# A change to a kernel

A Trainium2 kernel in raw Bass. Each change is traced through the code before it is run; then its result is given, and at the end why.

## The inputs

The reference program's inputs, by name, type and shape:

~~~text
x: float32 [3125, 256]
src: int32 [50000]
dst: int32 [50000]
L0_gnn_W: float32 [256, 256]
L0_gnn_att_src: float32 [4, 64]
L0_gnn_att_dst: float32 [4, 64]
L0_gnn_bias: float32 [256]
L0_mix_Wqkv: float32 [768, 256]
L0_mix_bqkv: float32 [768]
L0_mix_Wproj: float32 [256, 256]
L0_mix_bproj: float32 [256]
L0_mix_temperature: float32 [1, 8, 1, 1]
L0_ffn_Wg: float32 [8, 256]
L0_ffn_bg: float32 [8]
L0_ffn_W1: float32 [8, 1024, 256]
L0_ffn_b1: float32 [8, 1024]
L0_ffn_W2: float32 [8, 256, 1024]
L0_ffn_b2: float32 [8, 256]
~~~

## The kernel

This version passes the check below. Parts that the changes do not touch are left out, as marked.

~~~python
from contextlib import ExitStack, contextmanager
import concourse.bass as bass
from concourse import mybir
F32 = mybir.dt.float32
I32 = mybir.dt.int32
U32 = mybir.dt.uint32
BF16 = mybir.dt.bfloat16
U8 = mybir.dt.uint8
ALU = mybir.AluOpType
ACT = mybir.ActivationFunctionType
X = mybir.AxisListType.X
ds = bass.ds
P = 128
# ... lines 14 to 16 left out
GH, GD = 4, 64
MH, MD = 8, 32
NE, HID = 8, 1024
NT = -(-N // P)
TAIL = N - (NT - 1) * P
NP = NT * P
KD = D // P
HC = HID // P
AH = 2 * GH
# ... lines 26 to 32 left out
EP = 392
EPAD = EP * P
GE = 256
NG = EPAD // GE
NS = NG + NT - 1
TE = GE // P
NSP = 2 * P
SB = 2
# ... lines 41 to 48 stand in the diff
BIG = 1e30
TOPK = 2
JB = 4
# ... lines 52 to 59 left out
        self.eng, self.sem, self.n, self.i, self.per, self.k = eng, sem, 0, None, 0, 0
# ... lines 61 to 99 left out
def gps_layer(nc, x, src, dst, wcat, wgt, att_src, att_dst, gbias, bqkv, wpt, bproj, temp,
# ... lines 101 to 104 left out
    def sem(name):
        return ctx.enter_context(nc.semaphore(name))
    def dram(name, shape, dt=F32):
        return nc.dram_tensor(name, shape, dt, kind="Internal").ap()
    def ap(t, off, pairs):
        return bass.AP(t.tensor, t.offset + off, pairs)
    def rows(t, n, w, off=0):
        return ap(t, off, [[0, n], [1, w]])
    with ctx:
# ... lines 114 to 116 left out
        LC = NT // LW
        assert LC * LW == NT
        h_d = dram("h_d", [NP, D])
# ... lines 120 to 126 stand in the diff
        scr_d = dram("scr_d", [NG, GE * GH])
        dl_d = dram("dl_d", [NSP, GE], BF16)
        xn_d = dram("xn_d", [NP + P, D])
        AW = 32000
        GW = 4164
        arena = sb("arena", [P, AW + GW])
        res = sb("res", [P, NT, D])
        acc = sb("acc", [P, NT * ACOL])
        identf = sb("identf", [P, P])
# ... lines 136 to 139 left out
        iota_p = sb("iota_p", [P, 1])
        nas = sb("nas", [P, NT, AH])
        small = sb("small", [P, 612])
        A = arena[:, :]
        G = arena[:, AW:AW + GW]
        C = acc[:, :]
        S = small[:, :]
        def view(base, off, words, pat=None, **kw):
            v = base[:, off:off + words]
            return v.rearrange(pat, **kw) if pat else v
        AP0 = KD * NP
        W0 = AP0 + 11008
        RG0 = W0 + 2304
        OH0 = RG0 + NBUF * SB * TE * ACOL
        WM0 = OH0 + OB * SB * TE * P
        DL0 = WM0 + NS * TE * AH
        G20 = DL0 + 2560
# ... lines 157 to 161 left out
        wh_s = view(C, 0, KD * HX, "p (k n) -> p k n", k=KD)
        wgt_s = view(C, 528, KD * D, "p (k n) -> p k n", k=KD)
        xn = [view(C, 1040 + u * D, D) for u in range(XB)]
        CB = 8
        below = [view(C, 2064 + u * EP, EP) for u in range(CB)]
# ... lines 167 to 171 left out
        phi = [view(A, AP0 + g * HF, HF, "p (h f) -> p h f", h=QC) for g in range(KD)]
        XE = 3
        ext = [view(A, AP0 + 4096 + u * MH * EW, MH * EW, "p (h c) -> p h c", h=MH) for u in range(XE)]
        o = AP0 + 4096 + XE * MH * EW
# ... lines 176 to 184 left out
        zsq = [view(A, AP0 + u * QC * BW, QC * BW, "p (h n) -> p h n", h=QC) for u in range(2)]
        o = AP0 + 2 * QC * BW
        ftc = [view(A, AP0 + g * 512, 512) for g in range(KD)]
        lcb = view(A, AP0 + 1024, 4 * P)
# ... lines 189 to 209 left out
        nodes = sb("nodes", [P, 1])
        gb = [view(A, RG0 + u * SB * TE * ACOL, SB * TE * ACOL, "p (k c) -> p k c", c=ACOL) for u in range(NBUF)]
        oh = [view(A, OH0 + u * SB * TE * P, SB * TE * P, "p (k v) -> p k v", v=P) for u in range(OB)]
# ... lines 213 to 220 stand in the diff
        W2 = NE * KD * HID
        WEND = W2 + NE * HC * D
        W1P = 4
        assert KD * NP % W1P == 0 and (RG0 - KD * NP) % W1P == 0 and (WEND - RG0) % W1P == 0
# ... lines 225 to 234 left out
        FOFF = RG0
        FP = 2 * GH
        FM = 2 * JB
        NQ = P // JB
        EF = 328
        EI = EP - EF
        NM = EF * FP
        NHI = 112
        LB = 4
        lob = [view(A, AP0 + u * NM // 2, NM // 2).bitcast(BF16) for u in range(LB)]
        hib = [view(A, AP0 + LB * NM // 2 + u * NM // 4, NM // 4).bitcast(U8) for u in range(LB)]
        mskd = [view(A, FOFF + u * EF, EF) for u in range(FM)]
        o = FOFF + FM * EF
        HW = NS * TE * AH // HX
        HL = min(2560 // HX, NT - HW)
        hrow = [view(A, WM0 + u * HX, HX) for u in range(HW)] + [view(A, DL0 + u * HX, HX) for u in range(HL)]
# ... lines 251 to 259 left out
        part_i = view(A, o, EP).bitcast(I32)
        src_i = view(A, o + EP, EP).bitcast(I32)
        lo_b = view(A, o + 2 * EP, EP // 2).bitcast(BF16)
        hi_b = view(A, o + 2 * EP + 200, EP // 4).bitcast(U8)
        o += 2 * EP + 300
        fst = [view(A, o + u * EF, EF) for u in range(2)]
        o += 2 * EF
# ... lines 267 to 273 left out
        assert o <= RG0 + (NBUF - 2) * SB * TE * ACOL and LB * (NM // 2 + NM // 4) <= 9408
        QO = AP0 + 9408
# ... lines 276 to 283 left out
        sco = view(A, WM0, EP * GH, "p (h e) -> p h e", h=GH)
        scot = view(A, WM0 + EP * GH, EP * GH, "p (e h) -> p e h", h=GH)
        pn = [sb(f"pn{c}", [P, MD]) for c in range(NQC)]
        pn16 = sb("pn16", [P, MD])
# ... lines 288 to 296 stand in the diff
        fsrc = view(C, 5336, 2 * GE, "p (u w) -> p u w", u=2)
        fdl = view(C, 5848, 2 * GE, "p (u w) -> p u w", u=2)
        fdlb = view(C, 4312, GE).bitcast(BF16).rearrange("p (u w) -> p u w", u=2)
        sl_max = view(C, 0, 2 * GE * (GH + 1), "p (u w c) -> p u w c", u=2, c=GH + 1)
        sl_sco = view(C, 2744, 2 * GE * GH, "p (u w c) -> p u w c", u=2, c=GH)
        FL = 4800
        flag = view(C, FL, NS * TE)
        tables = sb("tables", [P, 2 * NS * TE])[:, :]
        dsc_i = view(tables, 0, EP).bitcast(I32)
        dsc = view(tables, EP, EP)
        tsrc = view(tables, 0, NS * TE).bitcast(I32)
        tdl = view(tables, NS * TE, NS * TE)
        dslot = view(A, RG0 + (NBUF - 2) * SB * TE * ACOL, NS * 12 // 2).bitcast(BF16).rearrange("p (q h s) -> p q h s", h=GH, q=3)
        adT = view(A, AP0 + 9472, GH * P)
        tselT = view(A, AP0 + 9984, 2 * P)
        tsel = view(A, AP0 + 10240, 2 * NT, "p (u t) -> p u t", u=2)
        dres = view(A, AP0 + 10292, 2 * NS, "p (h s) -> p h s", h=2)
        ts_row = sb("ts_row", [1, NSP], I32)
        ej_row = ts_row[:, 0:P]
        ps = ctx.enter_context(nc.psum_tensor("ps", [P, 8, 512], F32))
        psf = ps[:, :, :].rearrange("p b w -> p (b w)")
        SLOT_AT = (0, 9, 17)
        CHAIN = 24
        LOCAL = 40
# ... lines 321 to 333 stand in the diff
        def edges(step):
# ... lines 335 to 342 stand in the diff
            n = max(0, 2 * (r - KD) + slot)
            return min(n, NT)
        def width(b):
# ... lines 346 to 351 left out
        v_step, a_step, g_step, p_step = sem("vector_steps"), sem("scalar_steps"), sem("gpsimd_steps"), sem("tensor_steps")
# ... lines 353 to 364 left out
        s_hst = sem("h_rows_stored")
# ... lines 366 to 368 left out
        s_nrm = sem("norms")
        s_prep = sem("score_fetch_inputs")
        s_lod = sem("source_parts_stored")
        s_lol = [sem(f"source_parts_loaded{u}") for u in range(LB)]
# ... lines 373 to 376 left out
        s_fe = sem("score_rows_in_sbuf")
        s_scd = sem("score_rows_stored")
        s_scl = sem("edge_scores_loaded")
# ... lines 380 to 411 left out
        s_slg = sem("slot_rows_gathered")
        s_slf = sem("slot_rows_converted")
        s_slt = sem("slot_rows_transposed")
# ... lines 415 to 422 stand in the diff
        s_dv = sem("destination_scores_read")
        s_wl = sem("log_weights")
        s_we = sem("weights")
# ... lines 426 to 453 left out
        assert NBUF == 2 * JB
# ... lines 455 to 475 left out
        s_slw = sem("slot_values_placed")
        s_dpu = sem("local_onehots_used")
# ... lines 478 to 546 left out
        xn2 = view(C, 0, NT * D, "p (t c) -> p t c", t=NT)
        lo1 = [view(C, k * NT * P, NT * P, "p (t r) -> p t r", t=NT) for k in range(2)]
        resf = res[:, :, :].rearrange("p t c -> p (t c)")
        slotv = [resf[:, k * NT * 2 * NJ:(k + 1) * NT * 2 * NJ].rearrange("p (t v j) -> p t v j", t=NT, v=2) for k in range(2)]
        xfT = [view(C, u * D, D, "p (k n) -> p k n", k=KD) for u in range(2)]
        XF = 2 * JB
        xf = [view(C, 512 + u * D, D) for u in range(JB)] + [view(G, 1000 + NE * D + u * D, D) for u in range(XF - JB)]
        assert 1000 + NE * D + (XF - JB) * D <= GW and NJ % XF == 0
        HH = HID // 2
        EO = 512 + JB * D
        w1c = [view(C, EO + u * KD * HH, KD * HH, "p (k n) -> p k n", k=KD) for u in range(2)]
        hT = [view(C, EO + 2048 + u * HID, HID, "p (c n) -> p c n", c=HC) for u in range(2)]
        ys = [view(C, EO + 4096 + u * D, D) for u in range(2)]
# ... lines 560 to 578 left out
        def _(sp):
# ... lines 580 to 584 left out
            full = E // EP
            def load_edges(t, v, done):
                for a, b in ((0, full - full % 16), (full - full % 16, full)):
                    sp.dma_start(v[a:b, :], t[a * EP:b * EP].rearrange("(p e) -> p e", e=EP)).then_inc(done, 16)
                sp.dma_start(v[full:full + 1, 0:E - full * EP],
                             t[full * EP:E].rearrange("(a e) -> a e", a=1)).then_inc(done, 16)
            sp.wait_ge(s_epad, 1)
# ... lines 592 to 611 stand in the diff
            sp.dma_start(dst_d.rearrange("g w -> (g w)").rearrange("(p e) -> p e", e=EP), dsc_i).then_inc(s_edst, 16)
            def load_parts(m):
                u = m % LB
                if m >= LB:
# ... lines 616 to 622 stand in the diff
            sp.dma_start(bqk_s, rows(bqkv, P, 2 * D)).then_inc(s_w, 16)
            sp.dma_start(bv_s, rows(bqkv, P, D, 2 * D)).then_inc(s_w, 16)
            sp.dma_start(tempb, rows(temp, P, MH)).then_inc(s_w, 16)
            for t in range(NT):
                sp.wait_ge(s_hrow, t + 1)
                sp.dma_start(h_d[t * P:(t + 1) * P, :], hrow[t][:, 0:D]).then_inc(s_hst, 16)
            for m in range(LB, NQ // 2):
# ... lines 630 to 634 left out
                if m % 4 == 2 and m > 2:
                    store_scores(m // 4 - 1)
                if m == 7:
                    sp.wait_ge(s_hst, 16 * NT)
# ... lines 639 to 656 stand in the diff
            sp.dma_start(wpt_s, wpt).then_inc(s_wpt, 16)
            sp.dma_start(bgb, rows(bg, P, NE)).then_inc(s_gw, 16)
            sp.dma_start(wg_s, wg).then_inc(s_gw, 16)
            sp.dma_start(b1_s[:, :], b1).then_inc(s_w2, 16)
            sp.wait_ge(s_hst, 16 * NT)
# ... lines 662 to 674 left out
            load_weights(KD * NP, RG0, W1P)
            sp.wait_ge(s_accd, NS)
            load_weights(RG0, WEND, W1P)
# ... lines 678 to 695 left out
        def _(pool):
# ... lines 697 to 699 left out
            pool.memset(identf[:, :], 0.0)
            st(pool.memset(onesf[:, :], 1.0))
            pool.affine_select(out=identf[:, :], in_=identf[:, :], compare_op=ALU.not_equal, fill=1.0,
# ... lines 703 to 707 left out
            pool.iota(iota_p[:, :], pattern=[[0, 1]], base=0, channel_multiplier=1,
# ... lines 709 to 726 left out
            def gather_scores(a, z):
                for g in range(a, z):
                    pool.indirect_dma_start(gat[:, g, :], None, asr_d,
                                            bass.IndirectOffsetOnAxis(gi[:, g:g + 1], 0)).then_inc(s_ga, 16)
# ... lines 731 to 735 left out
            for u in range(2):
                idx = bass.IndirectOffsetOnAxis(gs_i[:, u:u + 1], 0)
                pool.indirect_dma_start(sl_src[:, u, :], None, src_d, idx).then_inc(s_slg, 16)
# ... lines 739 to 745 stand in the diff
                if b >= NBUF:
                    pool.wait_ge(s_agg, SB * (b - NBUF + 1))
                for k in range(SB * TE):
                    j = b * SB * TE + k
                    pool.indirect_dma_start(gb[u][:, k, 0:D], None, h_d,
                                            bass.IndirectOffsetOnAxis(tsrc[:, j:j + 1], 0)).then_inc(s_gg[u], 16)
            pool.wait_ge(s_sh, 1)
            pool.wait_ge(s_mxd, 16)
            for u in range(2):
                idx = bass.IndirectOffsetOnAxis(gs_i[:, u:u + 1], 0)
# ... lines 756 to 758 left out
            for u in range(2):
                idx = bass.IndirectOffsetOnAxis(gs_i[:, u:u + 1], 0)
                pool.indirect_dma_start(sl_max[:, u].rearrange("p w c -> p (w c)"), None, max_d, idx).then_inc(s_slg, 16)
            pool.wait_ge(s_dpu, NL)
# ... lines 763 to 778 left out
            def load_tokens(j):
                if j >= XF:
                    pool.wait_ge(s_ft, j - XF + 1)
                pool.indirect_dma_start(xf[j % XF], None, xn_d,
                                        bass.IndirectOffsetOnAxis(pidx[:, j:j + 1], 0)).then_inc(s_fx[j % XF], 16)
            def add_results(j):
# ... lines 785 to 787 left out
                pool.indirect_dma_start(out, bass.IndirectOffsetOnAxis(pidx[:, j:j + 1], 0),
# ... lines 789 to 799 left out
        def _(act):
# ... lines 801 to 843 left out
                    act.wait_ge(s_below, t - CB + 1)
                A_.activation(below[t % CB], dsc, ACT.Sign, bias=edge0[:, t:t + 1], scale=-1.0, accum_out=cnt[:, t:t + 1])\
                  .then_inc(s_below, 1)
# ... lines 847 to 865 stand in the diff
                    act.wait_ge(s_agg, SB * (b - NBUF + 1))
                m = b * SB * TE
                A_.copy(gb[u][:, :, D:ACOL], wm[:, m:m + SB * TE, :])
            def scaled_messages(b):
# ... lines 870 to 872 left out
                for k in range(0 if b < early else KA, SB * TE):
# ... lines 874 to 881 left out
            def squares(t):
                u = t % 2
                act.wait_ge(s_prv, t + 1)
                if t:
                    act.wait_ge(s_ss, t)
                A_.activation(qksq, qk[u], ACT.Square).then_inc(s_sq, 1)
            def norms(t):
                u = t % 2
                act.wait_ge(s_ss, t + 1)
                if t >= 2:
                    act.wait_ge(s_qn, t - 1)
                A_.activation(rn[u], ssq[u], ACT.Sqrt).then_inc(s_nrm, 1)
            def wrap(t):
                u = t % XE
                act.wait_ge(s_qn, t + 1)
                A_.copy(ext[u][:, :, 2 * MD + 1:EW], ext[u][:, :, MD + 1:MD + 1 + SQ]).then_inc(s_kx, 1)
            def windows(t):
                act.wait_ge(s_kx, t + 1)
                if t:
                    act.wait_ge(s_phi, KD * t)
                else:
                    act.wait_ge(s_dv, NL // 2)
                A_.copy(kwin, ext[t % XE][:, :, MD + 1:EW]).then_inc(s_kp, 1)
# ... lines 905 to 911 left out
            def q_out(t):
                act.wait_ge(s_qt, t + 1)
                A_.copy(qT[:, :, t * P:(t + 1) * P], ps[:, 4, D:2 * D].rearrange("p (g n) -> p g n", g=KD)).then_inc(s_qtc, 1)
# ... lines 915 to 921 stand in the diff
                    A_.copy(w[:, k % 2, o:o + GH, :], v).then_inc(s_slw, 1)
# ... lines 923 to 933 stand in the diff
                slot_words(p, u, k)
# ... lines 935 to 940 stand in the diff
            act.wait_ge(s_slg, 16 * 8)
            A_.copy(C[:, 0:FL].rearrange("p (n c) -> p n c", n=20), under(zrow[:, 0:FL // 20], 20)).then_inc(s_accz, 1)
            q = (NT * ACOL - FL - NS * TE) // 8
            A_.copy(C[:, FL + NS * TE:].rearrange("p (n c) -> p n c", n=8), under(zrow[:, 0:q], 8)).then_inc(s_accz, 1)
            for i, q in enumerate((slice(0, HALF), slice(HALF, NS * TE))):
# ... lines 946 to 952 stand in the diff
                if 0 <= t - 3 < NT:
                    own_squares(t - 3)
                edge_columns(edges(step)[0:1])
                if 0 <= t - 1 < NT:
                    norms(t - 1)
                edge_columns(edges(step)[1:])
                if 0 <= t - 2 < NT:
                    windows(t - 2)
                if t < NT:
                    squares(t)
                if 0 <= t - 2 < NT:
                    q_out(t - 2)
            for step in range(S_T, S_A):
                edge_columns(edges(step))
# ... lines 967 to 985 left out
            for n in range(ZR + 1):
                if n < ZR:
                    squares_of_sums(n)
                edge_columns(edges(S_A + n))
# ... lines 990 to 1027 left out
        def _(pe):
            MM, TR = nc.tensor.matmul, nc.tensor.transpose
# ... lines 1030 to 1033 left out
            for k in range(KD):
                for c in range(KD):
                    last = MM(ps[:, 7, k * AH:(k + 1) * AH], wgt_s[:, c, k * P:(k + 1) * P], att_s[:, c, :],
# ... lines 1037 to 1080 left out
            def collect(i):
                q, k = i // FP, i % FP
                pe.wait_ge(s_fm, (i + 1) * JB)
                if k == 0 and q >= 2:
                    pe.wait_ge(s_fe, q - 1)
# ... lines 1086 to 1115 left out
            for i in range(NQ + 1):
                if i < NQ:
# ... lines 1118 to 1120 left out
                if i == CHAIN // JB - 1:
                    pe.wait_ge(s_below, NT)
                    MM(ps[:, 5, 256:288], onesf[:, :], cnt, start=True, stop=True).then_inc(s_side, 1)
# ... lines 1124 to 1128 left out
            def aggregate(b):
# ... lines 1130 to 1132 left out
                for s in range(SB):
                    if b:
                        pe.wait_ge(s_accd, SB * (b - 1) + s + 1)
                    for k in range(TE):
                        m = s * TE + k
                        last = MM(ps[:, 6 + s, 0:ACOL], oh[b % OB][:, m, :], gb[u][:, m, :],
# ... lines 1139 to 1144 left out
            def project(t):
                if t:
                    pe.wait_ge(s_prv, t)
                if t >= 3:
                    pe.wait_ge(s_qtc, t - 2)
                for o_, s in ((ps[:, 3, :], slice(0, 2 * D)), (ps[:, 4, 0:D], slice(2 * D, 3 * D))):
                    for k in range(KD):
                        last = MM(o_, xT[:, k, t * P:(t + 1) * P], wq_s[:, k, s], start=(k == 0), stop=(k == KD - 1))
                last.then_inc(s_prj, 1)
            def sums(t, groups=range(KD)):
# ... lines 1155 to 1157 left out
                for g in groups:
                    pe.wait_ge(s_ksq, KD * t + g + 1)
                    pe.wait_ge(s_phi, KD * t + g + 1)
                    for h in range(QC):
                        MM(ps[h * MD:(h + 1) * MD, g, :], vb[t % VB][0:n, (g * QC + h) * MD:(g * QC + h + 1) * MD],
                           phi[g][0:n, h, :], start=(t == 0), **kw)
                    for h in range(QC):
                        MM(ps[h * MD:(h + 1) * MD, 2, g * P:g * P + 2 * MD + 1],
                           vb[t % VB][0:n, (g * QC + h) * MD:(g * QC + h + 1) * MD], e_[0:n, g * QC + h, 0:2 * MD + 1],
                           start=(t == 0 and g == 0), **kw)
                    for h in range(QC):
                        last = MM(ps[h * MD:(h + 1) * MD, 2, g * P + 2 * MD + 1:g * P + 3 * MD + 2],
                                  e_[0:n, g * QC + h, MD + 1:2 * MD + 1], e_[0:n, g * QC + h, MD:2 * MD + 1], start=False, **kw)
                    last.then_inc(s_kv, 1)
            def q_T(t):
                u = t % 2
                if t + 2 < NT:
                    pe.wait_ge(s_prv, t + 3)
                elif t:
                    pe.wait_ge(s_qtc, t)
                pe.wait_ge(s_qn, t + 1)
                for g in range(KD):
                    last = TR(ps[:, 4, D + g * P:D + (g + 1) * P], qn[u][:, g * QC:(g + 1) * QC, :].rearrange("p h c -> p (h c)"),
                              identf[:, :])
                last.then_inc(s_qt, 1)
            def row_maxima():
                pe.wait_ge(s_sh, 1)
                pe.wait_ge(s_fe, 4)
                for q in range(2):
                    last = TR(ps[0:GH, 6, q * P:(q + 1) * P], chv[:, q, :], identf[:, :])
                last.then_inc(s_tr, 1)
            def carries():
                pe.wait_ge(s_sh, 2)
                for q, v in enumerate((links[0:GH, 0, :], links[0:GH, 2, :], heads_of[0:GH, 2, :])):
                    last = TR(ps[:, 6, 3 * P + q * GH:3 * P + (q + 1) * GH], v, identf[0:GH, 0:GH])
                last.then_inc(s_tr, 1)
            def local_scores(m):
                i = m // 2
                if m == 2:
                    pe.wait_ge(s_fe, 4)
                if m % 2 == 0 and i >= 2:
                    pe.wait_ge(s_dv, i - 1)
                pe.wait_ge(s_oht, m + 1)
                for s in range(LS):
# ... lines 1202 to 1208 stand in the diff
            def slot_words(p, u, k):
                if p >= 2:
                    pe.wait_ge(s_slw, p - 1)
                elif p == 0:
                    pe.wait_ge(s_b7, 1)
                for c in range(4 if k < 4 else TE):
                    if k < 2:
                        v = sl_max[:, u, k * P:(k + 1) * P, c]
                    elif k < 4:
# ... lines 1218 to 1227 stand in the diff
            carries()
            for m in range(2 * LOC_B, 2 * LOC_C):
                local_scores(m)
# ... lines 1231 to 1246 stand in the diff
                if 3 <= t < NT + 3:
                    sums(t - 3, (1,))
                if 0 <= t - 2 < NT:
                    q_T(t - 2)
                edge_sums(edges(step)[1:])
                if t < NT - 1:
                    project(t + 1)
            edge_sums(edges(S_T))
            pe.wait_ge(s_kvc, 1)
            pe.wait_ge(s_qtc, NT)
            for g in range(KD):
                for c in range(NQC):
                    last = TR(ps[:, 3 + g, c * P:(c + 1) * P], ftc[g][:, c * P:(c + 1) * P], identf[:, :])
            for c in range(2 * KD):
                last = TR(ps[:, 5, c * P:(c + 1) * P], lcb[:, c * P:(c + 1) * P], identf[:, :])
            last.then_inc(s_cft, 1)
            edge_sums(edges(S_T + 1))
            pe.wait_ge(s_kvc, 2)
            for g in range(KD):
                for c in range(NQC):
                    MM(ps[0:MD, 0, g * P:(g + 1) * P], pn[c][:, :], coef[g][:, c * P:(c + 1) * P], start=(c == 0), stop=False)
                last = MM(ps[0:MD, 0, g * P:(g + 1) * P], pn16[:, :], cf16[g], start=False, stop=True)
            last.then_inc(s_cft, 1)
            edge_sums(edges(S_T + 2))
            pe.wait_ge(s_kvc, 3)
            pe.wait_ge(s_wpt, 16)
            edge_sums(edges(S_T + 3))
            def mix_out(m):
                b, j = m // (BW // P), m % (BW // P)
                pe.wait_ge(s_yT, KD * (b + 1))
                for g in range(KD):
                    last = MM(ps[:, 5, 0:D], yT[b % 2][:, g, j * P:(j + 1) * P], wpt_s[:, g, :],
                              start=(g == 0), stop=(g == KD - 1))
                last.then_inc(s_mo, 1)
            def gram_products(r):
# ... lines 1282 to 1286 left out
                MM(ps[:, 5, 0:w], gram[g], qT[:, g, b * BW:b * BW + w], start=True, stop=True).then_inc(s_t, 1)
            def half_shifts(r):
# ... lines 1289 to 1291 left out
                MM(ps[:, 5, 0:w], pair16[:, :], qT[:, g, b * BW:b * BW + w], start=True, stop=True).then_inc(s_z16, 1)
            def denominators(r):
                w = width(r // KD)
                pe.wait_ge(s_z16s, r + 1)
                MM(ps[:, 5, 0:w], blocks[:, :], tq[r % 2][:, 0:w], start=True, stop=True).then_inc(s_dn, 1)
            def pair_sums(n):
# ... lines 1298 to 1300 left out
                for half in range(2):
                    if n:
                        pe.wait_ge(s_zs, 2 * n - 1 + half)
                    for h in (2 * half, 2 * half + 1):
                        last = MM(ps[:, h, 0:w], pairf[h * MD:(h + 1) * MD, c, :], qT[h * MD:(h + 1) * MD, g, b * BW:b * BW + w],
                                  start=True, stop=True)
                    last.then_inc(s_z, 1)
            def use(n):
# ... lines 1309 to 1314 left out
                for h in range(QC):
                    last = MM(ps[h * MD:(h + 1) * MD, 4, 0:w], coef[g][:, c * P + h * MD:c * P + (h + 1) * MD],
# ... lines 1317 to 1320 left out
                MM(ps[:, 4, 0:w], lin[g], qT[:, g, b * BW:b * BW + w], start=False, stop=False, skip_group_check=True)
                pe.wait_ge(s_z16s, r + 1)
                MM(ps[:, 4, 0:w], cf16[g], z16[:, 0:w], start=False, stop=True, skip_group_check=True).then_inc(s_y, 1)
            for n in range(ZR + 1):
# ... lines 1325 to 1332 left out
                edge_sums(edges(S_A + n))
# ... lines 1334 to 1362 left out
            MM(ps[:, 1, 0:NX], onesf[:, :], msum.rearrange("p t e -> p (t e)"), start=True, stop=True).then_inc(s_pre, 1)
            pe.wait_ge(s_sel, 3)
            MM(ps[0:1, 2, 0:P], ejc, identf[:, :], start=True, stop=True).then_inc(s_pre, 1)
# ... lines 1366 to 1405 left out
        def _(dve):
# ... lines 1407 to 1464 left out
            def source_parts():
# ... lines 1466 to 1471 left out
                V.tensor_copy(hi_b, part_i).then_inc(s_prep, 1)
# ... lines 1473 to 1488 left out
            st(V.tensor_copy(sl_p[:, 0:1], iota_p[:, :]))
            def low_onehots(m):
                dve.wait_ge(s_lol[m % LB], 32 * (m // LB) + 32)
                V.tensor_scalar(lob[m % LB], lob[m % LB], iota_p[:, 0:1], None, ALU.is_equal).then_inc(s_ohl, 1)
# ... lines 1493 to 1496 left out
            V.tensor_copy(pn[0][0:MD, :], identf[0:MD, 0:MD]).then_inc(s_pairb, 1)
# ... lines 1498 to 1508 left out
            def slot_tables():
                a, z = slice(0, NT), slice(1, NT + 1)
                dve.wait_ge(s_side, 1)
                st(V.tensor_scalar(offs, ps[:, 5, 256:288], 0.5, float(P * EP // 2), ALU.mult, ALU.add))
                st(V.memset(offs[:, NT:NT + 1], float(E)))
                st(V.tensor_copy(tint, offs))
                st(V.tensor_scalar(tint, tint, GE.bit_length() - 1, None, ALU.logical_shift_right))
                st(V.tensor_copy(fo, tint))
                st(V.tensor_scalar(tint, offs, float(GE - 1), None, ALU.add))
                st(V.tensor_scalar(tint, tint, GE.bit_length() - 1, None, ALU.logical_shift_right))
# ... lines 1519 to 1526 left out
                st(V.tensor_scalar(sl_p[:, 1:2], iota_p[:, :], float(P), None, ALU.add))
# ... lines 1528 to 1530 left out
                for u in range(2):
                    st(V.scalar_tensor_tensor(half32[:, a], iota_f[:, a], ts_p[:, u:u + 1], dif[:, a],
                                              ALU.is_equal, ALU.mult, accum_out=gs_p[:, u:u + 1]))
# ... lines 1534 to 1538 left out
                V.tensor_scalar(ends[0], dsc, dsc[:, 0:1], -BIG, ALU.not_equal, ALU.mult)
                V.tensor_scalar(ends[1], dsc, dsc[:, EP - 1:EP], -BIG, ALU.not_equal, ALU.mult)
                V.memset(fadd[:, 0:1], 0.0)
                V.memset(badd[:, EP - 1:EP], 0.0)
                V.tensor_copy(chv[:, 1, :], ap(dsc, EP - 1, [list(dsc.ap[0]), [0, GH]]))
                V.tensor_copy(chv[:, 2, :], ap(dsc, 0, [list(dsc.ap[0]), [0, GH]]))
                st(V.tensor_tensor(fadd[:, 1:EP], dsc[:, 1:EP], dsc[:, 0:EP - 1], ALU.is_equal))
                st(V.tensor_scalar(fadd[:, 1:EP], fadd[:, 1:EP], -1.0, BIG, ALU.add, ALU.mult))
                st(V.tensor_copy(badd[:, 0:EP - 1], fadd[:, 1:EP]))
                for u in range(2):
                    V.tensor_scalar(tsel[:, u, :], iota_f[:, 0:NT], ts_p[:, u:u + 1], None, ALU.is_equal)
# ... lines 1550 to 1557 left out
            R4, R5, R7 = (heads_of[0:GH, q, :] for q in range(3))
            n1 = P - 1
            def side(k):
                dve.wait_ge(s_side, k + 2)
                if k == 0:
                    V.tensor_copy(ts_row[:, :], ps[0:1, 5, 0:NSP]).then_inc(s_sided, 1)
                if k == 1:
# ... lines 1565 to 1570 stand in the diff
                    V.memset(M2, 0.0)
                    V.memset(R7, 0.0)
                    st(V.tensor_copy(heads_of[0:GH, 0:2, :], ps[0:GH, 5, 2 * P:4 * P].rearrange("p (q n) -> p q n", n=P)))
                    V.tensor_tensor(M0[:, 1:P], last_[:, 1:P], last_[:, 0:n1], ALU.is_equal)
                    V.tensor_tensor(M1[:, 1:P], first_[:, 1:P], last_[:, 0:n1], ALU.is_equal)
                    V.tensor_tensor(M2[:, 0:n1], first_[:, 0:n1], first_[:, 1:P], ALU.is_equal)
                    st(V.tensor_tensor(R7[:, 0:n1], last_[:, 0:n1], first_[:, 1:P], ALU.is_equal))
# ... lines 1578 to 1595 left out
            for n in range(P):
                m = n // FP
                if n % FP == 1 and m + 1 < P // FP:
# ... lines 1599 to 1603 left out
                if n % JB == 2 and n // JB - 1 in SIDE:
                    side(SIDE.index(n // JB - 1))
                dve.wait_ge(s_fp, n + 1)
                if n >= FM:
                    dve.wait_ge(s_fq, n // JB - 1)
                e = n % FP
                V.scalar_tensor_tensor(mskd[n % FM][0:NT * GH, :], hib[m % LB][0:NT * GH, e * EF:(e + 1) * EF], hi_of[0:NT * GH, 0:1],
                                       ps[0:NT * GH, n % 5, 0:EF], ALU.is_equal, ALU.mult).then_inc(s_fm, 1)
# ... lines 1612 to 1614 left out
            def heads(t):
                u = t % 2
                dve.wait_ge(s_prj, t + 1)
                if t >= VB:
                    dve.wait_ge(s_kv, KD * (t - VB + 1))
                V.tensor_tensor(vb[t % VB], ps[:, 4, 0:D], bv_s, ALU.add)
                if t >= 2:
                    dve.wait_ge(s_qn, t - 1)
                V.tensor_tensor(qk[u].rearrange("p h c -> p (h c)"), ps[:, 3, :], bqk_s, ALU.add).then_inc(s_prv, 1)
            def norms_a(t):
                dve.wait_ge(s_nrm, t + 1)
                return st.mark(V.reciprocal(rn[t % 2], rn[t % 2]))
            def squares_a(t):
                dve.wait_ge(s_sq, t + 1)
                return st.mark(V.tensor_reduce(ssq[t % 2], qksq, X, ALU.add))
            def norms_b(t, done):
                u = t % 2
                dve.wait_ge(v_step, done)
                return st.mark(V.tensor_tensor(rn[u][:, 0:MH], rn[u][:, 0:MH], tempb, ALU.mult))
            def squares_b(t, done):
                u = t % 2
                dve.wait_ge(v_step, done)
                V.tensor_tensor(ssq[u], ssq[u], ssmin, ALU.max).then_inc(s_ss, 1)
            def unit(t, done):
                u, x_ = t % 2, t % XE
                if t >= XE:
                    dve.wait_ge(s_kv, KD * (t - XE + 1))
                V.tensor_tensor(ext[x_][:, :, MD + 1:2 * MD + 1], qk[u][:, MH:2 * MH, :], over(rn[u][:, MH:2 * MH], MD), ALU.mult)
                dve.wait_ge(v_step, done)
                if t >= 2:
                    dve.wait_ge(s_qt, t - 1)
                V.tensor_tensor(qn[u], qk[u][:, 0:MH, :], over(rn[u][:, 0:MH], MD), ALU.mult).then_inc(s_qn, 1)
# ... lines 1647 to 1666 left out
            def edge_batches(batches):
                for b in batches:
# ... lines 1669 to 1674 left out
                    ins = V.tensor_tensor(oh[b % OB], under(iota_f[:, :], SB * TE), over(tdl[:, m:m + SB * TE], P), ALU.is_equal)
                    if b < early:
# ... lines 1677 to 1679 left out
                    if b >= early:
# ... lines 1681 to 1683 left out
            def edge_maxima():
                dve.wait_ge(s_scl, 16 * 4 * JB + 1)
                dve.wait_ge(s_dlst, 32)
                for h in range(GH):
                    ins = V.tensor_tensor_scan(fwd[:, :, h], fadd, sco[:, h, :], -BIG, ALU.add, ALU.max)
# ... lines 1689 to 1692 left out
                V.tensor_copy(chv[:, 0, :], mx5[:, EP - 1, 0:GH])
# ... lines 1694 to 1700 left out
            def carried_maxima():
# ... lines 1702 to 1704 left out
                V.tensor_scalar(mx5[:, EP - 1, GH:GH + 1], cin[:, 2, 0:1], -1.0, 1.0, ALU.mult, ALU.add)
                for q in range(2):
                    for h in range(GH):
                        ins = V.scalar_tensor_tensor(mx5[:, :, h], ends[q], cin[:, q, h:h + 1], mx5[:, :, h], ALU.add, ALU.max)
                    if q == 0:
# ... lines 1710 to 1717 stand in the diff
                V.tensor_reduce(dv[:, i * n:(i + 1) * n, :].rearrange("p m h -> p (m h)"),
                                ps[:, 5 + i % 2 * 2, 0:n * 12].rearrange("p (k q) -> p k q", q=3), X, ALU.add).then_inc(s_dv, 1)
            halves = (slice(0, HALF), slice(HALF, NS * TE))
            def score_logits(q):
                w0 = wm[:, q, 0:GH]
                st(V.tensor_tensor(w0, w0, dv[:, q, :], ALU.add))
                return V.scalar_tensor_tensor(w0, w0, 0.2, w0, ALU.mult, ALU.max)
            def log_weights(q):
                w0, w1, d = wm[:, q, 0:GH], wm[:, q, GH:AH], dv[:, q, :]
                st(V.tensor_tensor(d, d, w1, ALU.add))
# ... lines 1728 to 1741 stand in the diff
            for i in range(LOC_A):
                local_values(i)
            row_maxima()
            for m in range(2 * LOC_B, 2 * LOC_C):
                local_onehots(m)
# ... lines 1747 to 1771 stand in the diff
                    done = norms_b(t - 2, done)
                    unit(t - 2, done)
                if 0 <= t - 3 < NT:
                    pairs(t - 3, 0)
                if 0 <= t - 1 < NT:
                    summed = squares_a(t - 1)
                    squares_b(t - 1, summed)
                edge_batches(edges(step)[0:1])
                if 0 <= t - 3 < NT:
                    pairs(t - 3, 1)
                if t < NT:
                    heads(t)
                edge_batches(edges(step)[1:])
# ... lines 1785 to 1798 left out
            edge_batches(edges(S_T))
# ... lines 1800 to 1803 left out
            edge_batches(edges(S_T + 1))
# ... lines 1805 to 1809 left out
            edge_batches(edges(S_T + 2))
            edge_batches(edges(S_T + 3))
# ... lines 1812 to 1833 left out
            for n in range(ZR + 1):
                r, c = n // NQC, n % NQC
                edge_batches(edges(S_A + n))
# ... lines 1837 to 2003 left out
def kernel(**inputs):
# ... lines 2005 to 2008 left out
    def chunks(w):
# ... lines 2010 to 2033 left out
~~~

## The check

Each version is built for the chip and then run in the instruction-level simulator with its race detector on. The run must end, and the outputs must be finite and agree with the reference within bounds. A version can fail by a data race, a semaphore race, a deadlock, NaN or inf, wrong values, a read of memory that it has not written, or a refusal by the build. The simulator fills memory that was never written with NaN and refuses most reads of bytes that still belong to an earlier tile.

## Change 1, to the kernel above

~~~diff
--- before.py
+++ after.py
@@ -41,8 +41,8 @@
 NBT = NS // SB
 NBUF, OB = 8, 3
 KA = 2
-EN, ED = 17, 16
-ER = 2
+CN, CD = 3, 2
+EN, ED = 67, 56
 assert NS % SB == 0 and NG * GE == EPAD
 ACOL = D + 2 * GH
 PAD_DST = 4096
@@ -120,7 +120,7 @@
         lo_d = dram("lo_d", [328 * P], BF16)
         hi_d = dram("hi_d", [328 * P], U8)
         asr_d = dram("asr_d", [P * NT, GH])
-        sc_d = dram("sc_d", [P, GH, 328])
+        sc_d = dram("sc_d", [4, P, 328])
         src_d = dram("src_d", [NG, GE], I32)
         dst_d = dram("dst_d", [NG, GE], I32)
         max_d = dram("max_d", [NG, GE * (GH + 1)])
@@ -213,8 +213,10 @@
         wm = view(A, WM0, NS * TE * AH, "p (m c) -> p m c", c=AH)
         LS = 10
         NL = NS // LS
-        DB = 6
-        dlb = [view(A, o_, 1280).bitcast(BF16) for o_ in (DL0, DL0 + 1280, RG0, RG0 + 1280, RG0 + 2560, RG0 + 3840)]
+        dlb = [view(b_, o_, 1280).bitcast(BF16) for b_, o_ in
+               ((A, DL0), (A, DL0 + 1280), (C, 0), (C, 2744), (A, RG0), (A, RG0 + 1280), (A, RG0 + 2560), (A, RG0 + 3840))]
+        dl_of = [m if m < 4 else (4, 5, 6, 7, 0, 1)[(m - 4) % 6] for m in range(NL)]
+        dl_use = [dl_of[:m].count(dl_of[m]) for m in range(NL)]
         assert NL * LS == NS and LS * GE // 2 == 1280 and 4 * 1280 <= (NBUF - 2) * SB * TE * ACOL
         w1_s = view(A, 0, NE * KD * HID, "p (e k n) -> p e k n", e=NE, k=KD)
         w2_s = view(A, NE * KD * HID, NE * HC * D, "p (e c n) -> p e c n", e=NE, c=HC)
@@ -288,9 +290,9 @@
         mx5 = view(C, 0, EP * (GH + 1), "p (e h) -> p e h", h=GH + 1)
         fadd = view(C, 1960, EP)
         badd = view(C, 2352, EP)
-        ends = [view(A, AP0 + 7872 + u * EP, EP) for u in range(2)]
+        ends = [view(A, RG0 + 7656 + u * EP, EP) for u in range(2)]
         links = view(A, OH0 + 908, 4 * P, "p (q n) -> p q n", n=P)
-        heads_of = view(A, AP0 + 8656, 3 * P, "p (q n) -> p q n", n=P)
+        heads_of = view(A, WM0 + 2 * EP * GH, 3 * P, "p (q n) -> p q n", n=P)
         fwd = view(C, 2744, EP * GH, "p (e h) -> p e h", h=GH)
         sl_src = view(C, 5336, 2 * GE, "p (u w) -> p u w", u=2).bitcast(I32)
         sl_dst = view(C, 5848, 2 * GE, "p (u w) -> p u w", u=2).bitcast(I32)
@@ -321,13 +323,13 @@
         EG = 18
         SIDE = (8, 10, 12, 13, 15, 17, 19)
         S_T = NT + 4
-        S_EDGE = 0
+        S_EDGE = 3
         S_A = S_T + 4
         S_END = S_A + ZR + 1
-        early = ER * (S_A - S_EDGE)
+        early = (S_T - S_EDGE) * CN // CD + S_A - S_T
         KW = MD + SQ
         kwin = ps[:, 5, 0:MH * KW].rearrange("p (h c) -> p h c", c=KW)
-        LOC_A, LOC_B, LOC_C = 2, 3, 4
+        LOC_A, LOC_B, LOC_C, LOC_D, LOC_E = 2, 3, 4, 5, 8
         HALF = NL // 2 * LS * TE
         SCO_WORDS = ((0, 2), (0, 3), (1, 2), (1, 3))
         MAX_WORDS = ((0, 0), (0, 1), (0, 4), (1, 0), (1, 1), (1, 4))
@@ -335,8 +337,10 @@
             def due(s):
                 if s < S_EDGE:
                     return 0
+                if s < S_T:
+                    return (s - S_EDGE) * CN // CD
                 if s < S_A:
-                    return ER * (s - S_EDGE)
+                    return (S_T - S_EDGE) * CN // CD + s - S_T
                 return min(NBT, early + (s - S_A) * EN // ED)
             return range(due(step), NBT if step == S_END - 1 else due(step + 1))
         def mixed(r, slot):
@@ -415,8 +419,8 @@
         s_slc = sem("slot_words_placed")
         s_dlst = sem("local_destinations_stored")
         s_accz = sem("accumulator_cleared")
-        s_dl = [sem(f"local_destinations_loaded{u}") for u in range(2)] + s_lol
-        DL_BASE = [0, 0] + [2 * 16 * (NQ // 2 // LB)] * LB
+        s_dl = [sem(f"local_destinations_loaded{u}") for u in range(4)] + s_lol
+        DL_BASE = [0, 0, 0, 0] + [2 * 16 * (NQ // 2 // LB)] * LB
         s_gg = [sem(f"rows_gathered{u}") for u in range(NBUF)]
         s_oht = sem("onehot_rows")
         s_dp = sem("destination_scores")
@@ -592,20 +596,17 @@
             load_edges(src, src_i, s_esrc)
             sp.wait_ge(s_epad, 2)
             load_edges(dst, dsc_i, s_edst_l)
-            def store_scores(q, chunks=range(JB)):
+            def store_scores(q):
                 sp.wait_ge(s_fe, q + 1)
-                for c in chunks:
-                    sp.dma_start(ap(sc_d, (c * NQ + q * FP) * GH * EF, [[EF, NQ], [1, EF]]),
-                                 fst[q % 2][c * NQ:(c + 1) * NQ, :]).then_inc(s_scd, 16)
-            def load_scores(q, chunks=range(JB)):
-                sp.wait_ge(s_scd, 16 * JB * (q + 1))
-                for c in chunks:
-                    a = c * NQ + q * FP
-                    sp.dma_start(sco[a:a + FP, :, 0:EF], sc_d[a:a + FP]).then_inc(s_scl, 16)
+                sp.dma_start(sc_d[q], fst[q % 2]).then_inc(s_scd, 16)
+            def load_scores(q):
+                sp.wait_ge(s_scd, 16 * (q + 1))
+                for c in range(JB):
+                    sp.dma_start(sco[q * NQ + c:(q + 1) * NQ:JB, :, 0:EF],
+                                 sc_d[q, c * NQ:(c + 1) * NQ, :].rearrange("(k h) e -> k h e", h=GH)).then_inc(s_scl, 16)
             sp.wait_ge(s_prep, 1)
-            for c in range(JB):
-                for t, v in ((lo_d, lo_b), (hi_d, hi_b)):
-                    sp.dma_start(ap(t, c * EF, [[JB * EF, NQ], [1, EF]]), v[c * NQ:(c + 1) * NQ, 0:EF]).then_inc(s_lod, 16)
+            for t, v in ((lo_d, lo_b), (hi_d, hi_b)):
+                sp.dma_start(t.rearrange("(p e) -> p e", e=EF), v[:, 0:EF]).then_inc(s_lod, 16)
             sp.wait_ge(s_esrc, 48)
             sp.dma_start(src_d.rearrange("g w -> (g w)").rearrange("(p e) -> p e", e=EP), src_i).then_inc(s_edst, 16)
             sp.wait_ge(s_edst_l, 48)
@@ -616,7 +617,7 @@
                     sp.wait_ge(s_fq, 2 * (m - LB + 1))
                 sp.dma_start(lob[u], rows(lo_d, P, NM, m * NM)).then_inc(s_lol[u], 16)
                 sp.dma_start(hib[u][0:NHI, :], rows(hi_d, NHI, NM, m * NM)).then_inc(s_lol[u], 16)
-            sp.wait_ge(s_lod, 16 * 2 * JB)
+            sp.wait_ge(s_lod, 16 * 2)
             for m in range(LB):
                 load_parts(m)
             sp.dma_start(wq_s, wcat[:, :, D:]).then_inc(s_w, 16)
@@ -639,18 +640,19 @@
                 if m % 4 == 3 and m > 3:
                     load_scores(m // 4 - 1)
             def load_locals(m):
-                if m >= DB:
-                    sp.wait_ge(s_dpu, m - DB + 1)
+                if dl_use[m]:
+                    sp.wait_ge(s_dpu, max(k for k in range(m) if dl_of[k] == dl_of[m]) + 1)
                 d = dl_d[m * LS:(m + 1) * LS, :]
-                sp.dma_start(dlb[m % DB], bass.AP(d.tensor, d.offset, [[0, P], [1, LS * GE]])).then_inc(s_dl[m % DB], 16)
+                sp.dma_start(dlb[dl_of[m]], bass.AP(d.tensor, d.offset, [[0, P], [1, LS * GE]])).then_inc(s_dl[dl_of[m]], 16)
             sp.wait_ge(s_dlst, 32)
-            load_locals(0)
-            load_locals(1)
-            store_scores(3, range(JB // 2))
-            load_scores(3, range(JB // 2))
+            for m in range(4):
+                load_locals(m)
+            store_scores(3)
+            load_scores(3)
+            sp.wait_ge(s_scl, 16 * JB * 4 + 1)
             sp.wait_ge(s_sided, 7)
             sp.wait_ge(s_fq, NQ)
-            for m in range(2, NL):
+            for m in range(4, NL):
                 load_locals(m)
             sp.dma_start(xn_d[NP:NP + P, :], zrow).then_inc(s_zero, 16)
             sp.wait_ge(s_wl, 2)
@@ -739,7 +741,7 @@
                 pool.indirect_dma_start(sl_dst[:, u, :], None, dst_d, idx).then_inc(s_slg, 16)
             gather_scores(EG, EI)
             pool.wait_ge(s_hst, 16 * NT)
-            pool.wait_ge(s_scd, 16 * 4 * JB)
+            pool.wait_ge(s_scd, 16 * 4)
             pool.wait_ge(s_sided, 7)
             def gather(b):
                 u = b % NBUF
@@ -847,19 +849,11 @@
             for q in range(4):
                 act.wait_ge(s_fq, FP * (q + 1))
                 if q >= 2:
-                    act.wait_ge(s_scd, 16 * JB * (q - 1))
+                    act.wait_ge(s_scd, 16 * (q - 1))
                 act.copy(fst[q % 2], ps[:, 6 + q % 2, 0:EF]).then_inc(s_fe, 1)
-            act.wait_ge(s_fe, 4)
-            for c in range(JB // 2, JB):
-                act.dma_start(ap(sc_d, (c * NQ + 3 * FP) * GH * EF, [[EF, NQ], [1, EF]]),
-                              fst[1][c * NQ:(c + 1) * NQ, :]).then_inc(s_scd, 16)
             act.wait_ge(s_ga, 16 * EI)
             act.wait_ge(s_hst, 16 * NT)
             A_.copy(sco[:, :, EF:EP], gat.rearrange("p g h -> p h g")).then_inc(s_scl, 1)
-            act.wait_ge(s_scd, 16 * JB * 4)
-            for c in range(JB // 2, JB):
-                a = c * NQ + 3 * FP
-                act.dma_start(sco[a:a + FP, :, 0:EF], sc_d[a:a + FP]).then_inc(s_scl, 16)
             def weight_columns(b):
                 u = b % NBUF
                 if b >= NBUF:
@@ -915,7 +909,7 @@
             def slot_words(p, u, k):
                 n = min(P, NS - u * P)
                 act.wait_ge(s_slt, p + 1)
-                v = ps[:, 3 + p % 2, :].rearrange("p (c s) -> p c s", s=P)[:, :, 0:n]
+                v = ps[:, (0, 2)[p % 2], :].rearrange("p (c s) -> p c s", s=P)[:, :, 0:n]
                 if k < 4:
                     o = (GH, 0)[k // 2]
                     w = wm[:, u * P * TE:(u * P + n) * TE, :].rearrange("p (s k) c -> p k c s", k=TE)
@@ -923,11 +917,14 @@
                 else:
                     f = flag[:, u * P * TE:(u * P + n) * TE].rearrange("p (s k) -> p k s", k=TE)
                     A_.copy(f, v[:, 0:TE, :]).then_inc(s_slw, 1)
+            squares(0)
             act.wait_ge(s_scl, 16 * 4 * JB + 1)
             A_.copy(scot, sco.rearrange("p h e -> p e h")).then_inc(s_sct, 1)
             act.wait_ge(s_sct, 1)
             act.dma_start(scr_d.rearrange("g w -> (g w)").rearrange("(p e) -> p e", p=P),
                           scot.rearrange("p e h -> p (e h)")).then_inc(s_mxd, 16)
+            norms(0)
+            squares(1)
             act.wait_ge(s_b7, 1)
             act.wait_ge(s_mxd, 16)
             for p, (u, k) in enumerate(SCO_WORDS):
@@ -935,6 +932,10 @@
             act.wait_ge(s_shr, 1)
             act.dma_start(max_d.rearrange("g w -> (g w)").rearrange("(p e) -> p e", p=P),
                           mx5.rearrange("p e h -> p (e h)")).then_inc(s_mxd, 16)
+            wrap(0)
+            norms(1)
+            squares(2)
+            q_out(0)
             for p, (u, k) in enumerate(MAX_WORDS):
                 slot_words(len(SCO_WORDS) + p, u, k)
             act.wait_ge(s_zrow, 1)
@@ -946,7 +947,8 @@
                 act.wait_ge(s_wl, i + 1)
                 A_.activation(wm[:, q, 0:GH], wm[:, q, 0:GH], ACT.Exp).then_inc(s_we, 1)
             act.wait_ge(s_we, 2)
-            for step in range(S_T):
+            windows(0)
+            for step in range(S_EDGE, S_T):
                 t = step
                 if 0 <= t - 2 < NT:
                     wrap(t - 2)
@@ -1202,7 +1204,7 @@
                     for k in range(TE):
                         j = s * TE + k
                         c = (m % 2 * LS * TE + j) * 12
-                        last = MM(ps[:, 5 + i % 2 * 2, c:c + 12], dlb[m % DB][:, j * P:(j + 1) * P],
+                        last = MM(ps[:, 5 + i % 2 * 2, c:c + 12], dlb[dl_of[m]][:, j * P:(j + 1) * P],
                                   dslot[:, :, :, m * LS + s].rearrange("p q h -> p h q"),
                                   start=True, stop=True)
                 last.then_inc(s_dpu, 1)
@@ -1218,10 +1220,12 @@
                         v = sl_sco[:, u, (k - 2) * P:(k - 1) * P, c]
                     else:
                         v = sl_max[:, u, c * P:(c + 1) * P, GH]
-                    last = TR(ps[:, 3 + p % 2, c * P:(c + 1) * P], v, identf[:, :])
+                    last = TR(ps[:, (0, 2)[p % 2], c * P:(c + 1) * P], v, identf[:, :])
                 last.then_inc(s_slt, 1)
+            project(0)
             for m in range(2 * LOC_A):
                 local_scores(m)
+            project(1)
             row_maxima()
             for m in range(2 * LOC_A, 2 * LOC_B):
                 local_scores(m)
@@ -1231,16 +1235,21 @@
             pe.wait_ge(s_slg, 16 * 6)
             for p, (u, k) in enumerate(SCO_WORDS):
                 slot_words(p, u, k)
-            for m in range(2 * LOC_C, NL):
+            for m in range(2 * LOC_C, 2 * LOC_D):
+                local_scores(m)
+            project(2)
+            q_T(0)
+            for m in range(2 * LOC_D, 2 * LOC_E):
                 local_scores(m)
             pe.wait_ge(s_slg, 16 * 8)
             for p, (u, k) in enumerate(MAX_WORDS):
                 slot_words(len(SCO_WORDS) + p, u, k)
+            for m in range(2 * LOC_E, NL):
+                local_scores(m)
             pe.wait_ge(s_slw, 10)
-            for step in range(S_T):
+            project(3)
+            for step in range(S_EDGE, S_T):
                 t = step
-                if t == 0:
-                    project(t)
                 if 3 <= t < NT + 3:
                     sums(t - 3, (0,))
                 edge_sums(edges(step)[0:1])
@@ -1565,6 +1574,7 @@
                     V.tensor_copy(adT[0:NT, :], ps[0:NT, 5, :]).then_inc(s_sided, 1)
                 if k == 2:
                     V.tensor_copy(tselT[0:NT, :], ps[0:NT, 5, 0:2 * P])
+                    dve.wait_ge(s_hst, 16 * NT)
                     last_, first_ = heads_of[0:GH, 0, :], heads_of[0:GH, 1, :]
                     V.memset(M0, 0.0)
                     V.memset(M1, 0.0)
@@ -1710,8 +1720,9 @@
                         st(ins)
                 ins.then_inc(s_shr, 1)
             def local_onehots(m):
-                dve.wait_ge(s_dl[m % DB], DL_BASE[m % DB] + 16 * (m // DB) + 16)
-                V.tensor_scalar(dlb[m % DB], dlb[m % DB], iota_p[:, 0:1], None, ALU.is_equal).then_inc(s_oht, 1)
+                u = dl_of[m]
+                dve.wait_ge(s_dl[u], DL_BASE[u] + 16 * dl_use[m] + 16)
+                V.tensor_scalar(dlb[u], dlb[u], iota_p[:, 0:1], None, ALU.is_equal).then_inc(s_oht, 1)
             def local_values(i):
                 n = 2 * LS * TE
                 dve.wait_ge(s_dpu, 2 * i + 2)
@@ -1728,14 +1739,15 @@
                 V.tensor_tensor(w1, w1, over(flag[:, q], GH), ALU.mult)
                 st(V.scalar_tensor_tensor(d, d, 0.2, d, ALU.mult, ALU.max))
                 V.tensor_tensor(w0, w0, d, ALU.subtract).then_inc(s_wl, 1)
-            def locals_of(a, z):
-                for m in range(2 * a, 2 * z):
-                    local_onehots(m)
-                for i in range(a, z):
-                    local_values(i)
+            for m in range(2):
+                local_onehots(m)
+            heads(0)
+            for m in range(2, 2 * LOC_A):
+                local_onehots(m)
+            dve.wait_ge(s_dpu, 2 * LOC_A)
             V.tensor_scalar(mx5[:, 0:EP - 1, GH], badd[:, 0:EP - 1], -1.0, None, ALU.is_lt)
-            for m in range(2 * LOC_A):
-                local_onehots(m)
+            squares_b(0, squares_a(0))
+            heads(1)
             edge_maxima()
             for m in range(2 * LOC_A, 2 * LOC_B):
                 local_onehots(m)
@@ -1747,25 +1759,36 @@
             carried_maxima()
             for i in range(LOC_A, LOC_C):
                 local_values(i)
-            for i in range(LOC_C, NL // 2):
+            for m in range(2 * LOC_C, 2 * LOC_D):
+                local_onehots(m)
+            done = norms_a(0)
+            done = norms_b(0, done)
+            unit(0, done)
+            squares_b(1, squares_a(1))
+            heads(2)
+            for i in range(LOC_D, LOC_E):
                 local_onehots(2 * i)
                 local_onehots(2 * i + 1)
-                if i > LOC_C:
+                local_values(i - 1)
+            local_values(LOC_E - 1)
+            dve.wait_ge(s_slw, 4)
+            st(score_logits(halves[0]))
+            dve.wait_ge(s_slw, 10)
+            log_weights(halves[0])
+            for i in range(LOC_E, NL // 2):
+                local_onehots(2 * i)
+                local_onehots(2 * i + 1)
+                if i > LOC_E:
                     local_values(i - 1)
             local_values(NL // 2 - 1)
-            dve.wait_ge(s_slw, 4)
-            for q in halves:
-                ins = score_logits(q)
-            st(ins)
-            dve.wait_ge(s_slw, 10)
-            for q in halves:
-                log_weights(q)
+            st(score_logits(halves[1]))
+            log_weights(halves[1])
             dve.wait_ge(s_wl, 2)
             V.memset(flag, 0.0).then_inc(s_accz, 1)
             dve.wait_ge(s_accz, 3)
             dve.wait_ge(s_zero, 16)
             dve.wait_ge(s_bias, NT)
-            for step in range(S_T):
+            for step in range(S_EDGE, S_T):
                 t = step
                 if 0 <= t - 2 < NT:
                     done = norms_a(t - 2)
~~~

### Trace

**1. Hunks in order.**
- Constants: `ER` goes; `CN, CD = 3, 2`, `EN, ED = 67, 56`.
- `sc_d` becomes `[4, P, 328]`.
- `dlb` grows from six to eight buffers, two of them in C at 0 and 2744; `dl_of`, `dl_use` replace `m % DB`.
- `ends` moves to RG0+7656, `heads_of` to WM0+2·EP·GH.
- `S_EDGE = 3`, new `early`, `due`, and `LOC_D`, `LOC_E`.
- `s_dl` gets four own semaphores plus `s_lol`; `DL_BASE` follows.
- SP: score stores and loads, parts store, `s_lod` and `s_scd` counts, an added `s_scl` wait. Pool: `s_scd` count.
- ACT: its score DMAs go; slot words move to banks 0 and 2; first projection stages are hoisted.
- PE: `project(0..3)` and `q_T(0)` are hoisted, locals split. DVE: the matching hoists, an `s_hst` wait, logits and weights by half.

**2. Sizes.** NS = 195+NT must be a multiple of 10, and NT·GH must fit NHI = 112; `x` has 3125 rows and P = 128, so NT = 25, NS = 220, NL = 22, HALF = 220. MH·MD = 256 gives D = 256, KD = 2, ACOL = 264. AP0 = 6400, RG0 = 19712, OH0 = 28160, WM0 = 29696, DL0 = 33216.

**3. Score layout.** Do the rows still reach their partitions? The parts are now stored as `"(p e) -> p e"`, so slot n is partition n. The old code put partition c·32+i at slot 4i+c and stored fst row c·32+4k+h of round q to partition c·32+8q+k, which fixes slot n = 4(8q+k)+c. In the new order that slot is partition 32q+4k+c. `sco[q * NQ + c:(q + 1) * NQ:JB, :, 0:EF]` with `"(k h) e -> k h e"` writes partition 32q+c+4k from row c·32+4k+h. q=0, c=0 gives 0,4,…,28; q=3, c=3 gives 99,…,127. Both agree. The partition step sits in dim 0, and the one-row step rule in the Trainium skill's SBUF page is for compute engines.

**4. Counts.** Parts: two DMAs, `16 * 2`. Stores: SP does q=0 at m=6, 1 at 10, 2 at 14, 3 after the loop; each load waits for its full 16(q+1) before the next store is issued, so no partial mix meets a wait. ACT's q=2 waits 16, q=3 waits 32; fst reuse is covered. Pool waits 64. `s_scl`: 4·4·16 = 256 plus ACT's 1, waited as the total 257. SP's new wait needs that ACT copy, which depends on `s_ga` and `s_hst`, not on later SP work. Closed.

**5. One-hot buffers.** `dl_of` is 0..3, then 4,5,6,7,0,1 for m=4..9, 10..15, 16..21. m=8 waits `s_dpu` 1; m=10 waits 5; m=21 (buffer 1, last user 15) waits 16. DVE waits for m=4 are 128+16 on `s_lol[0]`, whose earlier total is 4 rounds · 32 = 128. Each reload follows the matmul that used the buffer, so no wait can be met by two loads in flight.

**6. Does the C pair collide?** Buffers 2 and 3 take C 0..1280 and 2744..4024. Earlier users are `wh_s`, `wgt_s`, `xn` and `below` (2064..5200); the `cnt` matmul waits `s_below, NT`, and the slot tables behind `s_dlst` need it. `fadd` and `badd` are at 1960..2744, outside. The next writers are `mx5` (0..1960) and `fwd` (2744..4312), both on DVE after `dve.wait_ge(s_dpu, 2 * LOC_A)`, four uses done. That line closes it.

**7. `heads_of`.** WM0+3136..3520 ends exactly at DL0. `sco` and `scot` end at 3136, but `hrow` covers those bytes too; `dve.wait_ge(s_hst, 16 * NT)` precedes the first memset of R7 and the copy. Can that wait hang? side(2) falls at n=54. The low one-hots for m=4 are prepared near n=25 and need `load_parts(4)`, which SP issues after every `s_hrow` wait; so the stores are already issued. The later overwrite by SCO slot words (u=1 covers words 2048..3520) waits on `s_slt`, issued by PE after `carries()` read row 2, itself after `s_sh` 2. MATMULs complete in order on TensorE, as the PSUM page says.

**8. `ends`.** RG0+7656..8440 follows `dslot` (7656 is its end: 6336+1320) and stays under 8448. It lies in gb[7]. The first Pool gather range is left out, but dslot shares gb[6] and gb[7] until the locals finish, and the printed `pool.wait_ge(s_dpu, NL)` follows. The fetch buffers stop at RG0+6336 by the assert.

**9. Banks.** project(0) writes 3 and 4; products n%5 in those banks were all read before PE's last collect (`s_fm`). Slot words in 0 and 2: same argument; sums into 0..2 come after `pe.wait_ge(s_slw, 10)`. Locals keep 5 and 7, and kwin in 5 waits `s_dv` 11. project(2) waits `s_prv` 2, q_T(0) waits `s_prv` 3 and `s_qn` 1, project(3) waits `s_qtc` 1. No bank is shared unordered.

**10. Deadlock walk.** PE: project(0), locals 0–3, project(1), maxima, locals 4–7 with carries, SCO words, 8–9, project(2), q_T(0), 10–15, MAX words, 16–21, project(3). DVE heads(0) needs `s_prj` 1; its `s_dpu` 4 needs `s_fe` 4, which SP's first two stores allow. squares(0) on ACT follows the gat copy. DVE heads(1) precedes edge_maxima, so row_maxima is reachable. norms_a(0) needs ACT norms(0), placed before ACT's `s_b7` wait. unit(0), squares(1), heads(2) then serve wrap(0), norms(1), squares(2), q_out(0). PE's locals at m=14 wait `s_dv` 6, given at i=6; m=16 waits 7, and local_values(7) is done before `s_slw`. MAX words need no later DVE work. No cycle in the printed lines.

**11. Half weights.** Half 0 is columns 0..220; local_values 0..7 fill 320. `s_slw` 10 precedes the flags. ACT's Exp on half 0 is disjoint from DVE's half 1.

**12. Edge schedule.** due(3)=0, due(4)=1, due(28)=37, due(29)=39, due(33)=43 = `early`; ranges join. The hoisted steps 0..2 match the old loop bodies, with no edge batch due there.

**13. Early projection buffers.** qk, vb and ext overlap lob/hib (to AP0+7872), which are finished when DVE leaves the n loop. ends and heads_of have left the area; adT starts at 9472. The views and initial values in lines 176–184 and 276–283, and the `s_w` wait, are left out and not guessed at.

**14. Weighing.** No printed line yields a fault. The riskiest new access is the load of buffers 2 and 3 into C, closed by `dve.wait_ge(s_dpu, 2 * LOC_A)`; the rest of the risk is an unseen overlap with the hoisted projection, which would be a data race. The forecast is a pass.

Verdict before the run: it passes the check (chance of passing: 70 in 100).

### Result

The version failed with a data race.

~~~text
RaceCondition: Single-core race (core 0)
READ(arena) without proper synchronization with prior op WRITE(arena) which is DVE instruction #431, but this READ is only synchronized with DVE instructions through #430.
Prior Instruction I-13398 : DVE TensorReduce wait:S[local_onehots_used]>=20 out=[dt.float32@arena_set+16952:[[36164, 128], [1, 160]]] in=[dt.float32@ps_set+3584:[[4096, 128], [3, 160], [1, 3]]] op=AluOpType.add axis=AxisListType.X  update:S[destination_scores_read]++1
Current Instruction I-13401 : DVE TensorTensor out=[dt.float32@arena_set+31456:[[36164, 128], [8, 220], [1, 4]]] in=[dt.float32@arena_set+31456:[[36164, 128], [8, 220], [1, 4]], dt.float32@arena_set+16392:[[36164, 128], [1, 880]]] op=AluOpType.add  update:S[vector_steps]++1
~~~

## Trying a fix

The reader is `score_logits(halves[1])`: 31456 is WM0 + 220·8, and its second input is 880 words of `dv` from 16392. The writer waits for `s_dpu` 20, so it is `local_values(9)`; its 160 words from 16952 lie inside that input. `local_values(10)` follows, then the logits, with no DVE wait on either result. The `s_dpu` 22 wait proves only `local_onehots(21)`, issued before `local_values(9)`; program order is no fence. Formerly half 0's logits ran in between, and the `st` inside them completed everything earlier. The split that leaves `st(score_logits(halves[1]))` directly after `local_values(NL // 2 - 1)` set the race off. A repair needs a wait for the last value: `s_dv` 11. Half 0 needs none: `local_values(7)`'s `s_dpu` 16 already proves `local_values(5)`, its last input.

~~~diff
--- before.py
+++ after.py
@@ -1782,4 +1782,5 @@
                     local_values(i - 1)
             local_values(NL // 2 - 1)
+            dve.wait_ge(s_dv, NL // 2)
             st(score_logits(halves[1]))
             log_weights(halves[1])
~~~

Each of the eleven `local_values` calls raises `s_dv` once, so 11 is the full total and proves both the ninth and the tenth index landed. All eleven are issued before the wait, and their `s_dpu` inputs need only earlier one-hots, so no deadlock arises. No space changes. The remaining risk is a second fault hidden later: the hoisted projection meeting the edge loop from step 3, or buffers set by left-out lines. Chance of passing: 84 in 100.

The patched version passed the check.

The pass confirms that the added `dve.wait_ge(s_dv, NL // 2)` cures the fault and brings no new one in the simulator; the patched version was not run on a chip. It keeps the split of the logits and weights, and gives up only starting half 1's logits before the last `local_values` completes. The cause's "completed everything earlier" is only likely, since the body of `st` is left out. The try's words that the `s_dpu` inputs "need only earlier one-hots" leave waits out: before the matmuls that raise `s_dpu`, PE also waits for `s_dv` and, ahead of m = 16, for what the MAX slot words need. No deadlock follows all the same, since the added wait needs only DVE work that is issued before it.

## Why change 1 failed

The rule comes from the message and from the VectorE page of the Trainium skill: the automatic DRAIN does not make a same-engine read-after-write safe, so a read of a result needs an explicit drain or a wait that proves its completion, be it on that instruction or on later work that implies it.

Harm on a chip is unclear (not run). One intervening op removed the measured staleness, which suits `local_values(9)`, but `local_values(10)` has none before the read; its words are the last 160 of those read.

The trace in hindsight. Step 11 went wrong. It counted "local_values 0..7 fill 320" for half 0 and checked that ACT's Exp on half 0 is disjoint from DVE's half 1, but never asked what orders the last `local_values` before `st(score_logits(halves[1]))`.

The removed lines would have shown the gap: `for q in halves:` put the half 0 logits ahead of half 1, and the new order has no such step directly after `local_values(NL // 2 - 1)`. Following PE's `pe.wait_ge(s_dv, i - 1)` to m = 20 gives only `s_dv` 9, so writes 9 and 10 stay open. The same count closes half 0: m = 14 waits `s_dv` 6, which covers columns 0 to 240 before `local_values(7)` can run.

Step 14 therefore ranked the wrong access as riskiest; the `dlb` load it chose is closed, as step 6 said. Its statement that no printed line yields a fault was false as well: the write, the read and the place of the missing wait all stand in printed lines.

To carry over. When a change splits or reorders a run of VectorE instructions, check every same-engine read-after-write that lost an intervening completion wait, and name the semaphore that now covers the last writes.
